# A change to a kernel

A Trainium2 kernel in raw Bass. Each change is traced through the code before it is run; then its result is given, and at the end why.

## The inputs

The reference program's inputs, by name, type and shape:

~~~text
L0_attn_hidden_states: float32 [2, 512, 512]
L0_attn_qkv_w: float32 [512, 1536]
L0_attn_qkv_b: float32 [1536]
L0_attn_out_w: float32 [512, 512]
L0_attn_out_b: float32 [512]
L0_ffn_W_gate: float32 [1376, 512]
L0_ffn_W_up: float32 [1376, 512]
L0_ffn_W_down: float32 [512, 1376]
L1_attn_Win: float32 [64, 512]
L1_attn_bin: float32 [64]
L1_attn_ln1_w: float32 [4, 64]
L1_attn_ln1_b: float32 [4, 64]
L1_attn_phz_re: float32 [4, 64]
L1_attn_phz_im: float32 [4, 64]
L1_attn_lc_re: float32 [4, 64]
L1_attn_lc_im: float32 [4, 64]
L1_attn_sc_lin: float32 [4, 64]
L1_attn_ln2_w: float32 [4, 64]
L1_attn_ln2_b: float32 [4, 64]
L1_attn_W1: float32 [4, 256, 64]
L1_attn_b1: float32 [4, 256]
L1_attn_W2: float32 [4, 64, 256]
L1_attn_b2: float32 [4, 64]
L1_attn_lnl_w: float32 [64]
L1_attn_lnl_b: float32 [64]
L1_attn_Wout: float32 [512, 64]
L1_attn_bout: float32 [512]
L1_ffn_w_gate: float32 [8, 170, 64]
L1_ffn_w_up: float32 [8, 170, 64]
L1_ffn_w_down: float32 [8, 64, 170]
~~~

## The kernel

This version passes the check below. Parts that the changes do not touch are left out, as marked.

~~~python
import numpy as np
import concourse.bass as bass
from concourse import mybir
f32 = mybir.dt.float32
f32r = mybir.dt.float32r
bf16 = mybir.dt.bfloat16
ALU = mybir.AluOpType
ACT = mybir.ActivationFunctionType
AX = mybir.AxisListType
P = 128
B, S, E, H = 2, 512, 512, 32
D = E // H
NT = S // P
KC = E // P
FC = 11
GROUPS = 8
PAIRS = 16
EPS = 1e-5
MASK_L, MASK_R = 163.0, 408.0
DEPTH, C1, F1 = 4, 64, 256
OCT, H8 = 8, 170
HID1 = OCT * H8
# ... lines 23 to 70 left out
    for kc in range(KC):
# ... lines 72 to 81 left out
    for kc in range(KC):
        at["ctxf", kc] = len(at)
    return at
TURN = turn_order()
TURNS = len(TURN)
assert TURNS % 2 == 0
U_QKV, U_FFN, U_DOWN, U_OUT = 0, 12, 12 + 2 * FC, 12 + 3 * FC
UNITS = U_OUT + KC
RAW, SPLIT = 4, 5
W_GATE, W_UP, W_DOWN = range(3)
FLAT = OCT * H8 * C1 // P
HCOLS = FC * P
# ... lines 94 to 100 stand in the diff
        out += [("hid", b, f, m, half) for f in range(FC) for m in range(2) for half in range(2)]
        out += [("down", b, pr, f) for pr in range(2) for f in range(FC)]
    return out
def steps1():
    items = items1()
    seq, n = [], 0
    def take(k):
        nonlocal n
        for _ in range(k):
# ... lines 110 to 116 stand in the diff
        for name, k in (LAYER[0:4] if q % 2 == 0 else LAYER[4:]):
# ... lines 118 to 123 left out
    take(len(items))
    return seq
# ... lines 126 to 143 stand in the diff
        size = int(np.prod(shape[1:])) * (2 if dt == bf16 else 4)
        if offset is None:
            offset = at[0]
            at[0] += (size + 31) // 32 * 32
        return nc.alloc_sbuf_tensor_at(name, shape, dt, offset=BASE + offset)
    BASE = (nc.sbuf_base + 31) // 32 * 32
    ident = sb("ident", [P, P], f32)
# ... lines 151 to 157 left out
    out_bias = sb("out_bias", [P, E], f32)
    half = sb("half", [P, 8], f32)
# ... lines 160 to 170 left out
    X = sb("X", [P, NT, E], f32)
    o_xn = at[0]
    XNh = sb("XNh", [P, KC, S], f32r)
    XNl = sb("XNl", [P, KC, S], f32r)
    o_qk = at[0]
    QK = [sb(f"QK{t}", [P, GROUPS, NT, 64], f32) for t in range(2)]
    TS = [sb(f"TS{t}", [P, 16, 64], f32r) for t in range(2)]
# ... lines 178 to 184 left out
    o_pt = at[0]
    PT = [sb(f"PT{n}", [P, 2560], f32) for n in range(3)]
    o_h = at[0]
    HT = sb("HT", [P, FC, S], f32)
    o_work = at[0]
    CU = sb("CU", [P, 512], f32)
    raw = [sb(f"raw{n}", [P, 512], f32) for n in range(RAW)]
    Wh = [sb(f"Wh{n}", [P, 512], f32r) for n in range(SPLIT)]
# ... lines 193 to 195 left out
    sS = sb("sS", [P, 512], f32)
    nm = sb("nm", [P, 2, 8], f32)
    stat = sb("stat", [P, NT, 6], f32)
    mv = sb("mv", [P, NT, 2], f32)
    vep = sb("vep", [P, NT], f32)
# ... lines 201 to 207 stand in the diff
    hsh = [sb(f"hsh{n}", [P, S], f32r, offset=o_stack + 4096 * n) for n in range(2)]
    hsl = [sb(f"hsl{n}", [P, S], f32r, offset=o_stack + 4096 * n + 2048) for n in range(2)]
    CTh = sb("CTh", [P, KC, S], f32r, offset=o_p)
    CTl = sb("CTl", [P, KC, S], f32r, offset=o_p + 8192)
# ... lines 212 to 215 left out
    wm = [sb(f"wm{w}", [P, FLAT], f32r, offset=o_p + 2720 * (12 + w)) for w in range(3)]
    TG = sb("TG", [P, KC, HCOLS], f32r, offset=o_qk)
# ... lines 218 to 224 stand in the diff
    TAB = [sb(f"TAB{n}", [P, 2, S], f32, offset=o_stack + 8192 + 4096 * n) for n in range(2)]
# ... lines 226 to 229 left out
    woT = sb("woT", [P, E], f32, offset=o_bias)
    bout = sb("bout", [P, E], f32, offset=o_bias + 2048)
    sel = sb("sel", [8, NT, P], f32, offset=o_bias + 4096)
# ... lines 233 to 238 stand in the diff
    ve1 = sb("ve1", [P, 8], f32, offset=o_work + 34816)
    rs1 = sb("rs1", [P, 8], f32, offset=o_work + 34816 + 32)
    rT = sb("rT", [8, P], f32, offset=o_work + 34816 + 64)
    winR = sb("winR", [P, KC, 192], f32, offset=o_h + 0)
    winH = sb("winH", [P, KC, 192], f32r, offset=o_h + 3072)
# ... lines 244 to 249 stand in the diff
    tr = [bank(f"tr{n}") for n in range(2)]
    cx = bank("cx")
# ... lines 252 to 257 stand in the diff
    MU = [w_, v_, xc, xs]
    def sem(name):
        return nc.alloc_semaphore(name)
    const_in = sem("const_in")
    x_in = sem("x_in")
    mask_ready = sem("mask_ready")
    x2_stored = sem("x2_stored")
    raw_in = [sem(f"raw_in{n}") for n in range(RAW)]
    hi_done = sem("hi_done")
    unit_ready = sem("unit_ready")
    down_used = sem("down_used")
    ones_set = sem("ones_set")
    stats = sem("stats")
    mv_ready = sem("mv_ready")
    eps_added = sem("eps_added")
    rstd_ready = sem("rstd_ready")
    xn_ready = sem("xn_ready")
    turned = sem("turned")
    tr_free = [sem(f"tr_free{n}") for n in range(2)]
    xh_ready = sem("xh_ready")
# ... lines 278 to 288 left out
    pv_done = sem("pv_done")
# ... lines 290 to 295 left out
    o_ready = sem("o_ready")
    s_out = sem("s_out")
    dtanh = sem("dtanh")
    comb = sem("comb")
# ... lines 300 to 307 left out
    tern_stored = sem("tern_stored")
# ... lines 309 to 328 stand in the diff
    decay_ready = sem("decay_ready")
    tab_step = sem("tab_step")
    proj_ready = sem("proj_ready")
# ... lines 332 to 364 left out
    scale_ready = sem("scale_ready")
# ... lines 366 to 376 stand in the diff
        return t.bitcast(f32)
    FU = 12 + 2 * FC
    def unit_free(n):
        b, u = divmod(n, UNITS)
        if u < U_FFN:
            return f_ready, FU * b + 4 * (u // KC) + 4
        if u < U_DOWN:
# ... lines 384 to 393 stand in the diff
        @block.sync
        def _(sp):
            for dst, src in ((ident[:, :], A["ident"]), (rope[:, :, :, :], A["rope"]),
                             (tb[:, 0:2 * P], A["mask"])):
# ... lines 398 to 415 stand in the diff
                        sp.wait_ge(unit_ready, n - RAW + 1)
                    sp.dma_start(raw[n % RAW][:, :], w_d[u]).then_inc(raw_in[n % RAW], 16)
                    if b == 0 and u == 4:
                        for w in range(3):
                            sp.dma_start(wc[w][:, :], A["tern_w"][w]).then_inc(wc_in, 16)
# ... lines 421 to 455 stand in the diff
                sp.dma_start(out[b, i], X2[b][:, i, :]).then_inc(out_stored, 16)
            sp.wait_ge(out_stored, 16 * B * NT)
        @block.gpsimd
        def _(pool):
# ... lines 460 to 469 stand in the diff
# ... lines 470 to 491 left out
            def polar():
# ... lines 493 to 515 left out
# ... lines 516 to 529 stand in the diff
# ... lines 530 to 536 left out
                for j in range(PAIRS):
# ... lines 538 to 542 left out
                    done = max(done, upto)
                for n in range(done, UNITS):
# ... lines 545 to 566 stand in the diff
                nc.gpsimd.tensor_scalar(TAB[l % 2][:, :, 0], ph[:, 4:6, l], 1.0, 0.0, mult, add).then_inc(tab_step, 1)
            def table_double(l, e):
# ... lines 569 to 571 left out
                nc.gpsimd.tensor_scalar(tabA[:, :, 0:m], T[:, :, 0:m], T[:, 0, m - 1:m], 1.0, mult, mult).then_inc(tab_step, 1)
                nc.gpsimd.tensor_scalar(tabB[:, :, 0:m], T[:, :, 0:m], T[:, 1, m - 1:m], 1.0, mult, mult).then_inc(tab_step, 1)
# ... lines 574 to 584 stand in the diff
            for n_step, step in enumerate(STEPS1):
                if step[0] == "item":
                    _, n, it = step
                    nxt = items1()[n + AHEAD] if n + AHEAD < len(items1()) else None
                    if nxt and nxt[0] == "down":
# ... lines 590 to 592 left out
                        nc.gpsimd.tensor_tensor(hsL[d % HS][:, :], H1[:, f, 256 * pr:256 * pr + 256], F32(hsH[d % HS][:, :]),
                                                sub).then_inc(hs1_ready, 1)
# ... lines 595 to 600 stand in the diff
                    nc.gpsimd.tensor_tensor(rs1[:, :], ve1[:, :], half[:, :], ALU.pow).then_inc(rs_ready, 1)
                elif step[0] == "centre" and step[1] % 2 == 1 and step[1] // 2 + 2 < DEPTH:
# ... lines 603 to 605 left out
        def _(pe):
            def turn(b, key, blocks):
                n = TURNS * b + TURN[key]
                if n >= 2:
                    pe.wait_ge(tr_free[n % 2], n // 2)
                for c, src in enumerate(blocks):
                    m = nc.tensor.transpose(tr[n % 2][:, c * P:(c + 1) * P], src, ident[:, :])
                m.then_inc(turned, 1)
            def passes(acc, lh, ll, rh, rl, first, last):
                nc.tensor.matmul(acc, lh, rh, start=first, stop=False)
                nc.tensor.matmul(acc, ll, rh, start=False, stop=False)
                return nc.tensor.matmul(acc, lh, rl, start=False, stop=last)
# ... lines 618 to 630 left out
# ... lines 631 to 648 stand in the diff
                            if n == 0:
                                pe.wait_ge(*copied(b, ("xn", kc)))
# ... lines 651 to 657 left out
                for s in range(SLOTS):
                    if score_in(s):
                        j, i = score_in(s)
# ... lines 661 to 666 stand in the diff
# ... lines 667 to 707 left out
                    if pv_in(s) and pv_in(s)[1] < NT:
# ... lines 709 to 721 left out
                        if kt == NT - 1:
                            m.then_inc(pv_done, 1)
# ... lines 724 to 763 stand in the diff
                    lhs = T[:, kc, f * P:(f + 1) * P]
                    nc.tensor.matmul(fb[mm][:, :], lhs, xh[:, kc, :], start=kc == 0, stop=False)
# ... lines 766 to 768 left out
# ... lines 769 to 775 stand in the diff
                for t in range(2):
                    c = slice(t * P, (t + 1) * P)
# ... lines 778 to 780 left out
            for step in STEPS1:
                kind = step[0]
                if kind == "item":
                    it = step[2]
                    if it[0] == "hid":
# ... lines 786 to 796 stand in the diff
# ... lines 797 to 853 left out
        def _(act):
            def copy_out(n, dst):
                act.wait_ge(turned, n + 1)
                return nc.scalar.activation(dst, tr[n % 2][:, :], ACT.Copy)
            def stack_out(b, g, i):
# ... lines 859 to 871 stand in the diff
# ... lines 872 to 876 left out
                for s in range(SLOTS):
# ... lines 878 to 899 left out
                    if down_in(s) is not None:
                        f = down_in(s)
                        act.wait_ge(*hidden(b, 2 * f + 1))
# ... lines 903 to 908 stand in the diff
                        if i == 0 and gp >= 3:
                            act.wait_ge(pv_done, (gp - 3) // 2 + 1)
                        n = TURNS * b + TURN["p", j, i]
                        copy_out(n, PT[gp % 3][:, 512 * i:512 * i + 512]).then_inc(tr_free[n % 2], 1)
                    if pv_in(s) and pv_in(s)[1] == NT:
                        g = pv_in(s)[0]
                        act.wait_ge(pv_done, GROUPS * b + g + 1)
# ... lines 916 to 941 stand in the diff
                    _, n, it = step
# ... lines 943 to 958 left out
                    if it[0] == "down" and it[3] == FC - 1:
                        _, b, pr, f = it
                        act.wait_ge(d1_used, down_number(b, pr, f) + 1)
                        for t in range(2):
                            n = 2 * (2 * b + pr) + t
                            act.wait_ge(g1_free, 2 * FC * (b + 1))
# ... lines 965 to 970 stand in the diff
                    nc.scalar.activation(sq_[:, :], sc[0][:, :], ACT.Square).then_inc(sq_ready, 1)
                    nc.scalar.activation(dS[:, :], sc[0][:, :], ACT.Copy).then_inc(ds_ready, 1)
# ... lines 973 to 995 left out
        def _(dve):
            def minus_hi(n, dst, hi):
                nc.vector.tensor_tensor(dst, tr[n % 2][:, :], F32(hi), ALU.subtract).then_inc(tr_free[n % 2], 1)
            def stack_out(b, g, i):
# ... lines 1000 to 1002 left out
                nc.vector.tensor_copy((QS, KS)[t][g % 2][:, p, :], tr[n % 2][:, :]).then_inc(tr_free[n % 2], 1)
# ... lines 1004 to 1025 stand in the diff
                    nc.vector.tensor_scalar(theta[:, 0, :], cx[:, 0:3], mean, 0.5, ALU.mult, ALU.mult).then_inc(theta_ready, 1)
# ... lines 1027 to 1068 left out
                for s in range(SLOTS):
# ... lines 1070 to 1114 left out
                    if turn_in(s) and turn_in(s)[1] not in T_BY_ACT:
# ... lines 1116 to 1121 left out
                        n = TURNS * b + TURN["p", j, i]
# ... lines 1123 to 1137 stand in the diff
                    dve.wait_ge(comb, 3 * n + 1)
                    dve.wait_ge(s_out, n + 1)
                    nc.vector.tensor_tensor(ab[:, :], ab[:, :], sS[:, :], ALU.mult).then_inc(comb, 1)
# ... lines 1141 to 1146 stand in the diff
            def step_done(ins):
# ... lines 1148 to 1173 stand in the diff
            nc.vector.tensor_scalar(hb1v[:, :], b1v[:, :], 0.5, None, ALU.mult).then_inc(vecs_ready, 1)
# ... lines 1175 to 1181 left out
            for step in STEPS1:
                kind = step[0]
                if kind == "item":
# ... lines 1185 to 1200 left out
                    if it[0] == "down" and it[3] == FC - 1:
                        _, b, pr, f = it
                        for t in range(2):
                            n = 2 * (2 * b + pr) + t
                            dve.wait_ge(d1_tanh, n + 1)
                            if b == 1:
# ... lines 1207 to 1212 stand in the diff
                elif kind == "var":
# ... lines 1214 to 1265 left out
                elif kind == "mlpout":
                    l = step[1] // 2
                    dve.wait_ge(o1_ready, l + 1)
                    dve.wait_ge(hb_ready, l + 1)
# ... lines 1270 to 1275 stand in the diff
                dve.wait_ge(s1_free, t + 1)
# ... lines 1277 to 1286 left out
def constants():
    half = D // 2
# ... lines 1289 to 1295 left out
    return {
        "ident": np.eye(P, dtype=np.float32),
        "rope": rope.astype(np.float32),
# ... lines 1299 to 1304 stand in the diff
    x = np.asarray(inputs["L0_attn_hidden_states"]).reshape(B, NT, P, E)
# ... lines 1306 to 1308 left out
        for kc in range(KC):
# ... lines 1310 to 1324 left out
    win = np.zeros((P, KC, 192), np.float32)
# ... lines 1326 to 1346 left out
    A = {name: nc.dram_tensor(name, a.shape, mybir.dt.from_np(a.dtype), kind="ExternalInput").ap() for name, a in arrays.items()}
# ... lines 1348 to 1351 left out
~~~

## The check

Each version is built for the chip and then run in the instruction-level simulator with its race detector on. The run must end, and the outputs must be finite and agree with the reference within bounds. A version can fail by a data race, a semaphore race, a deadlock, NaN or inf, wrong values, a read of memory that it has not written, or a refusal by the build. The simulator fills memory that was never written with NaN and refuses most reads of bytes that still belong to an earlier tile. The race detector takes semaphore waits and drains, with what follows from them, as order. Queue order serves between TensorE's matmuls and transposes, except in the row-tile case below; on another engine it does not order a compute instruction's write after an earlier compute instruction's read, whatever the distance. It also counts as data races, when nothing orders them, two engines on one PSUM bank and 32-partition quadrant, reads included; two matmuls from different row tiles of one tiling mode into one bank and quadrant; and two Pool instructions in which different Q7 cores both read or both write the same 16 partitions, the cores being counted from each operand's start partition. A wait on an engine's compute instruction covers its earlier compute instructions. Most reads of SBUF or PSUM bytes last written under another tensor's name are refused, padding included.

## Change 1, to the kernel above

~~~diff
--- before.py
+++ after.py
@@ -94,7 +94,7 @@
 SIGN = oct_signs()
 LAYER = [("centre", 1), ("var", 3), ("rsT", 1), ("spread", 7), ("centre", 1), ("var", 3), ("rsT", 1), ("spread", 2),
          ("mlp", 2), ("mlp", 2), ("mlpout", 1)]
-FIRST_ITEMS = 6
+FIRST = [("norm", 4), ("rows", 2), ("turn", 4)]
 def items1():
     out = []
     for b in range(B):
@@ -110,7 +110,9 @@
             if n < len(items):
                 seq.append(("item", n, items[n]))
                 n += 1
-    take(FIRST_ITEMS)
+    for name, k in FIRST:
+        seq.append((name,))
+        take(k)
     seq.append(("proj",))
     take(1)
     for q in range(2 * DEPTH + 1):
@@ -126,18 +128,10 @@
 def seq_count(seq, name, q):
     return sum(1 for x in seq if x[0] == name and x[1] == q)
 STEPS1 = steps1()
+DOWN_HI = [5 * PAIRS - 4 + n for n in range(FC + KC)]
 AHEAD, HS = 2, 4
 def down_number(b, pr, f):
     return FC * (2 * b + pr) + f
-def down_segments():
-    out = []
-    for i in range(OCT):
-        r, end = i * H8, (i + 1) * H8
-        while r < end:
-            n = min(end, (r // P + 1) * P) - r
-            out.append((i, r // P, r % P, r - i * H8, n))
-            r += n
-    return out
 def program(nc, A, out, stop_after_block0=False):
     at = [0]
     def sb(name, shape, dt, offset=None):
@@ -201,7 +195,9 @@
     rstd = sb("rstd", [P, NT], f32)
     rinv = sb("rinv", [P, 16], f32)
     assert BASE + at[0] <= nc.sbuf_usable_end, at[0]
-    xn = sb("xn", [P, NT, E], f32, offset=o_h)
+    xn_first = sb("xn_first", [P, NT, E], f32, offset=o_h)
+    xn_later = sb("xn_later", [P, NT, E], f32, offset=o_pt)
+    XB = sb("XB", [P, NT, E], f32, offset=o_pt + 8192)
     rx = [sb(f"rx{n}", [P, E], f32, offset=o_h + 8192 + 2048 * n) for n in range(2)]
     r1 = [sb(f"r1{n}", [P, E], f32, offset=o_h + 12288 + 2048 * n) for n in range(2)]
     r2 = sb("r2", [P, E], f32, offset=o_h + 16384)
@@ -218,7 +214,6 @@
     TU = sb("TU", [P, KC, HCOLS], f32r, offset=o_qk + 22528)
     TD = sb("TD", [P, FC, E], f32r, offset=o_h)
     H1 = sb("H1", [P, FC, S], f32, offset=o_pt)
-    xn1 = sb("xn1", [P, NT, E], f32, offset=o_pt)
     w1T = sb("w1T", [P, DEPTH, F1], f32, offset=o_pt + 22528)
     w2T = sb("w2T", [P, DEPTH, 2, C1], f32, offset=o_pt + 22528 + 4096)
     X20 = sb("X20", [P, NT, E], f32, offset=o_stack)
@@ -233,6 +228,7 @@
     Ds = [sb(f"Ds{b}", [P, NT, E], f32, offset=(o_xn, o_p)[b]) for b in range(B)]
     wk = [sb(f"wk{n}", [P, S], f32, offset=o_work + 2048 * n) for n in range(13)]
     wk12b = sb("wk12b", [P, S], f32, offset=o_bias + 6144)
+    xn_last = sb("xn_last", [P, NT, E], f32, offset=o_work)
     h_, hb_, sq_, dS, y_, tz, z_, y2, xc, xs, w_, v_, st_ = wk
     hsH = [sb(f"hsH{n}", [P, 2 * P], f32r, offset=o_work + 26624 + 2048 * n) for n in range(HS)]
     hsL = [sb(f"hsL{n}", [P, 2 * P], f32r, offset=o_work + 26624 + 2048 * n + 1024) for n in range(HS)]
@@ -244,6 +240,7 @@
     winL = sb("winL", [P, KC, 192], f32r, offset=o_h + 6144)
     XN1 = [(XNh, XNl), (XMh, XMl)]
     X2 = [X20, X]
+    NORM = [(X, xn_first, XN1[0]), (XB, xn_later, XN1[0]), (XB, xn_later, XN1[0]), (X, xn_last, XN1[1])]
     def bank(name):
         return nc.alloc_psum_tensor(name, [P, 512], f32)
     sc = [bank(f"sc{n}") for n in range(3)]
@@ -252,6 +249,7 @@
     fb = [bank(f"fb{n}") for n in range(2)]
     dn = [sc[0], sc[1], sc[2], fb[0]]
     ob = [fb[1], cx]
+    OUT_TILES = (3, 0, 1, 2)
     dn1 = [sc[2], cx]
     MT, MZ = [tz, z_], [y_, dS]
     t1, ab1 = st_, wk12b
@@ -309,20 +307,15 @@
     small_in = sem("small_in")
     small1_in = sem("small1_in")
     x20_in = sem("x20_in")
+    xb_in = sem("xb_in")
+    arranged = sem("arranged")
+    out_used = sem("out_used")
     wout_in = sem("wout_in")
-    mv1 = sem("mv1")
-    stats1 = sem("stats1")
-    eps1 = sem("eps1")
-    rstd1 = sem("rstd1")
-    xn1_ready = sem("xn1_ready")
-    xh1_ready = sem("xh1_ready")
     win_hi = sem("win_hi")
     win_ready = sem("win_ready")
     tg_in = sem("tg_in")
     tu_in = sem("tu_in")
     td_in = sem("td_in")
-    pads_set = sem("pads_set")
-    td_pad = sem("td_pad")
     vecs_ready = sem("vecs_ready")
     ph_step = sem("ph_step")
     polar_ready = sem("polar_ready")
@@ -366,11 +359,28 @@
     x_d, w_d, qkvb_d, outb_d = A["x"], A["w0"], A["qkv_b"], A["out_b"]
     x2_d = out if stop_after_block0 else nc.dram_tensor("x2_scratch", (B, NT, P, E), f32, kind="Internal").ap()
     tern_d = [nc.dram_tensor(f"tern{w}", (2, P * FLAT), f32, kind="Internal").ap() for w in range(3)]
-    def block_of(w, i, k, rows, width, first=0):
-        return (0 if SIGN[i, k] > 0 else P * FLAT) + (i ^ k) * rows * width + first * width
-    def signed_loads(w):
-        pairs = [[block_of(w, 2 * kc + x, k, C1, H8) for x in range(2)] for kc in range(KC) for k in range(OCT)]
-        return sum(1 if o1 > o0 else 2 for o0, o1 in pairs)
+    arr_d = [nc.dram_tensor(f"arranged{w}", shape, f32, kind="Internal").ap() for w, shape in
+             enumerate(((E, HCOLS), (E, HCOLS), (HCOLS, E)))]
+    def block_of(w, i, k, rows, width):
+        return (0 if SIGN[i, k] > 0 else P * FLAT) + (i ^ k) * rows * width
+    def arrangement():
+        out = []
+        for w in (W_GATE, W_UP, W_DOWN):
+            rows, width = (C1, H8) if w != W_DOWN else (H8, C1)
+            pitch = OCT * width if w == W_DOWN else HCOLS
+            for i in range(OCT):
+                for k in range(0, OCT, 2):
+                    o0, o1 = (block_of(w, i, k + x, rows, width) for x in range(2))
+                    src = bass.AP(tensor=tern_d[w].tensor, offset=o0, ap=[[width, rows], [o1 - o0, 2], [1, width]])
+                    dst = bass.AP(tensor=arr_d[w].tensor, offset=i * rows * pitch + k * width,
+                                  ap=[[pitch, rows], [width, 2], [1, width]])
+                    out.append((dst, src))
+            if w == W_DOWN:
+                out.append((arr_d[w][HID1:, :], A["zeros"].rearrange("(p n) -> p n", n=E)))
+            else:
+                out.append((arr_d[w][:, HID1:], A["zeros"].rearrange("(p n) -> p n", p=E)))
+        return out
+    ARRANGE = arrangement()
     def wide(ap, n):
         return ap.unsqueeze(1).broadcast_to([P, n, ap.shape[-1]])
     def F32(t):
@@ -384,10 +394,15 @@
             return f_ready, FU * b + 12 + u - U_FFN + 1
         if u < U_OUT:
             return down_used, FC * b + u - U_DOWN + 1
-        return o_ready, NT * (b + 1)
+        return out_used, KC * b + u - U_OUT + 1
+    def hi_by_act(n):
+        u = n % UNITS
+        return u < U_FFN or u >= U_DOWN
     def copied(b, key):
         n = TURNS * b + TURN[key]
         return tr_free[n % 2], n // 2 + 1
+    def norm_use(k, kc):
+        return TURNS * k + TURN["xn", kc] if k <= B else TURNS * B + KC + kc
     def hidden(b, w):
         return f_free, FU * b + 12 + w + 1
     with nc.Block() as block:
@@ -398,18 +413,9 @@
                 sp.dma_start(dst, src).then_inc(const_in, 16)
             sp.dma_start(qkv_bias[:, :], qkvb_d.partition_broadcast(P)).then_inc(const_in, 16)
             sp.dma_start(out_bias[:, :], outb_d.partition_broadcast(P)).then_inc(const_in, 16)
-            def signed_blocks(w, T, done):
-                for kc in range(KC):
-                    for k in range(OCT):
-                        o0, o1 = (block_of(w, 2 * kc + x, k, C1, H8) for x in range(2))
-                        for first, n, step in ((0, 2, o1 - o0),) if o1 > o0 else ((0, 1, 1), (1, 1, 1)):
-                            src = bass.AP(tensor=tern_d[w].tensor, offset=(o0, o1)[first], ap=[[step, n], [H8, C1], [1, H8]])
-                            rows = slice(64 * first, 64 * (first + n))
-                            sp.dma_start(F32(T[rows, kc, k * H8:(k + 1) * H8]), src).then_inc(done, 16)
+            copies = list(ARRANGE)
+            sp.dma_start(X[:, :, :], x_d[0].rearrange("t p e -> p t e")).then_inc(x_in, 16)
             for b in range(B):
-                if b:
-                    sp.wait_ge(x2_stored, 16 * b)
-                sp.dma_start(X[:, :, :], x_d[b].rearrange("t p e -> p t e")).then_inc(x_in, 16)
                 for u in range(UNITS):
                     n = b * UNITS + u
                     if n >= RAW:
@@ -421,35 +427,27 @@
                         for dst, src in ((centre_m[:, :], A["centre"]), (seq_mean[:, :], A["seq_mean"]), (vec[:, :], A["vec"]),
                                          (b1v[:, :], A["b1v"])):
                             sp.dma_start(dst, src).then_inc(small_in, 16)
-                    if b == B - 1 and u == U_DOWN + 2 and not stop_after_block0:
-                        sp.wait_ge(*copied(b, ("stack", GROUPS - 1, 3)))
-                        sp.wait_ge(*copied(b, ("stack", GROUPS - 1, 2)))
-                        sp.wait_ge(tern_stored, 96)
-                        signed_blocks(W_GATE, TG, tg_in)
-                if b == B - 1 and not stop_after_block0:
-                    sp.wait_ge(pv_done, GROUPS * B)
-                    for dst, src in ((w1T[:, :, :], A["w1T"]), (w2T[:, :, :, :], A["w2T"]), (woT[:, :], A["woT"]),
-                                     (sel[:, :, :], A["sel"]), (bout[:, :], A["bout"].partition_broadcast(P))):
-                        sp.dma_start(dst, src).then_inc(small1_in, 16)
-                    sp.wait_ge(*copied(b, ("ctxf", KC - 2)))
-                    sp.wait_ge(*copied(b, ("ctxf", KC - 1)))
-                    signed_blocks(W_UP, TU, tu_in)
-                    sp.wait_ge(down_used, FC * B)
-                    sp.dma_start(X20[:, :, :], x2_d[0].rearrange("t p e -> p t e")).then_inc(x20_in, 16)
-                    sp.dma_start(winR[:, :, :], A["win"]).then_inc(wout_in, 16)
-                    break
-                sp.wait_ge(comb, 3 * NT * (b + 1))
-                sp.dma_start(x2_d[b].rearrange("t p e -> p t e"), X[:, :, :]).then_inc(x2_stored, 16)
+                    if b == 0 and U_FFN + 4 <= u < U_DOWN:
+                        if u == U_FFN + 4:
+                            sp.wait_ge(tern_stored, 96)
+                        for _ in range(6):
+                            if copies:
+                                sp.dma_start(*copies.pop(0)).then_inc(arranged, 16)
+                    if b == 1 and u == 8:
+                        sp.wait_ge(comb, 3 * NT)
+                        sp.dma_start(x2_d[0].rearrange("t p e -> p t e"), X[:, :, :]).then_inc(x2_stored, 16)
+                    if b == 1 and u == U_FFN:
+                        sp.wait_ge(x2_stored, 16)
+                        sp.dma_start(X[:, :, :], x_d[1].rearrange("t p e -> p t e")).then_inc(x_in, 16)
+            assert not copies
             if stop_after_block0:
+                sp.wait_ge(comb, 3 * NT * B)
+                sp.dma_start(x2_d[1].rearrange("t p e -> p t e"), X[:, :, :]).then_inc(x2_stored, 16)
                 sp.wait_ge(x2_stored, 16 * B)
                 return
+            sp.wait_ge(arranged, 16 * len(ARRANGE))
             sp.wait_ge(proj_ready, 1)
-            sp.wait_ge(td_pad, 1)
-            for i, c, p0, d0, rows in down_segments():
-                for k in range(0, OCT, 2):
-                    o0, o1 = (block_of(W_DOWN, i, k + x, H8, C1, d0) for x in range(2))
-                    src = bass.AP(tensor=tern_d[W_DOWN].tensor, offset=o0, ap=[[C1, rows], [o1 - o0, 2], [1, C1]])
-                    sp.dma_start(F32(TD[p0:p0 + rows, c, k * C1:(k + 2) * C1]).rearrange("p (a o) -> p a o", a=2), src).then_inc(td_in, 16)
+            sp.dma_start(F32(TD[:, :, :]), arr_d[W_DOWN].rearrange("(c p) e -> p c e", p=P)).then_inc(td_in, 16)
             for t in range(B * NT):
                 b, i = divmod(t, NT)
                 sp.wait_ge(fin, 3 * (t + 1))
@@ -460,10 +458,11 @@
             nc.gpsimd.memset(half[:, :], -0.5).then_inc(ones_set, 1)
             nc.gpsimd.memset(V[:, :, :], 1.0).then_inc(ones_set, 1)
             def split(n):
-                pool.wait_ge(raw_in[n % RAW], 16 * (n // RAW + 1))
-                if n >= SPLIT:
-                    pool.wait_ge(*unit_free(n - SPLIT))
-                nc.gpsimd.tensor_scalar(Wh[n % SPLIT][:, :], raw[n % RAW][:, :], 1.0, 0.0, ALU.mult, ALU.add).then_inc(hi_done, 1)
+                if not hi_by_act(n):
+                    pool.wait_ge(raw_in[n % RAW], 16 * (n // RAW + 1))
+                    if n >= SPLIT:
+                        pool.wait_ge(*unit_free(n - SPLIT))
+                    nc.gpsimd.tensor_scalar(Wh[n % SPLIT][:, :], raw[n % RAW][:, :], 1.0, 0.0, ALU.mult, ALU.add).then_inc(hi_done, 1)
                 pool.wait_ge(hi_done, n + 1)
                 nc.gpsimd.tensor_tensor(Wl[n % SPLIT][:, :], raw[n % RAW][:, :], F32(Wh[n % SPLIT][:, :]),
                                         ALU.subtract).then_inc(unit_ready, 1)
@@ -516,14 +515,15 @@
                 step(nc.gpsimd.tensor_tensor(t[4], t[4], t[8], add))
                 nc.gpsimd.tensor_tensor(t[5], im, t[2], mult).then_inc(polar_ready, 1)
                 pool.wait_ge(polar_ready, 1)
+            def norm_rstd(k):
+                pool.wait_ge(mv_ready, NT * (k + 1))
+                nc.gpsimd.tensor_scalar(vep[:, :], mv[:, :, 1], EPS, 1.0, ALU.add, ALU.mult).then_inc(eps_added, 1)
+                pool.wait_ge(eps_added, k + 1)
+                nc.gpsimd.tensor_tensor(rstd[:, :], vep[:, :], half[:, 0:NT], ALU.pow).then_inc(rstd_ready, 1)
+            pool.wait_ge(ones_set, 2)
+            norm_rstd(0)
             for b in range(B):
                 u0 = UNITS * b
-                pool.wait_ge(mv_ready, NT * (b + 1))
-                nc.gpsimd.tensor_scalar(vep[:, :], mv[:, :, 1], EPS, 1.0, ALU.add, ALU.mult).then_inc(eps_added, 1)
-                pool.wait_ge(eps_added, b + 1)
-                if b == 0:
-                    pool.wait_ge(ones_set, 2)
-                nc.gpsimd.tensor_tensor(rstd[:, :], vep[:, :], half[:, 0:NT], ALU.pow).then_inc(rstd_ready, 1)
                 for n in range(0, 5):
                     split(u0 + n)
                 for t in range(2):
@@ -545,22 +545,11 @@
                     split(u0 + n)
                 if b == 0:
                     polar()
+                if not (stop_after_block0 and b):
+                    norm_rstd(b + 1)
             if stop_after_block0:
                 return
             mult, add, sub = ALU.mult, ALU.add, ALU.subtract
-            pool.wait_ge(*copied(B - 1, ("ctxf", KC - 2)))
-            pool.wait_ge(*copied(B - 1, ("ctxf", KC - 1)))
-            nc.gpsimd.memset(F32(TG[:, :, HID1:]).bitcast(mybir.dt.uint32), 0).then_inc(pads_set, 1)
-            nc.gpsimd.memset(F32(TU[:, :, HID1:]).bitcast(mybir.dt.uint32), 0).then_inc(pads_set, 1)
-            pool.wait_ge(wout_in, 16)
-            nc.gpsimd.tensor_scalar(winH[:, :, :], winR[:, :, :], 1.0, 0.0, mult, add).then_inc(win_hi, 1)
-            pool.wait_ge(win_hi, 1)
-            nc.gpsimd.tensor_tensor(winL[:, :, :], winR[:, :, :], F32(winH[:, :, :]), sub).then_inc(win_ready, 1)
-            for b in range(B):
-                pool.wait_ge(mv1, NT * (b + 1))
-                nc.gpsimd.tensor_scalar(vep[:, :], mv[:, :, 1], EPS, 1.0, add, mult).then_inc(eps1, 1)
-                pool.wait_ge(eps1, b + 1)
-                nc.gpsimd.tensor_tensor(rstd[:, :], vep[:, :], half[:, 0:NT], ALU.pow).then_inc(rstd1, 1)
             def table_start(l):
                 if l >= 2:
                     pool.wait_ge(h_ready1, 1 + 2 * (l - 2) + 1)
@@ -574,11 +563,14 @@
                 pool.wait_ge(tab_step, base + 2)
                 nc.gpsimd.tensor_tensor(T[:, 0, m:2 * m], tabA[:, 0, 0:m], tabB[:, 1, 0:m], sub).then_inc(tab_step, 1)
                 nc.gpsimd.tensor_tensor(T[:, 1, m:2 * m], tabB[:, 0, 0:m], tabA[:, 1, 0:m], add).then_inc(tab_step, 1)
+            pool.wait_ge(turned, TURNS * (B - 1) + TURN["p", PAIRS - 1, 4] + 1)
             table_start(0)
             for e in range(9):
                 table_double(0, e)
-            pool.wait_ge(proj_ready, 1)
-            nc.gpsimd.memset(F32(TD[:, FC - 1, :]).bitcast(mybir.dt.uint32), 0).then_inc(td_pad, 1)
+            pool.wait_ge(wout_in, 16)
+            nc.gpsimd.tensor_scalar(winH[:, :, :], winR[:, :, :], 1.0, 0.0, mult, add).then_inc(win_hi, 1)
+            pool.wait_ge(win_hi, 1)
+            nc.gpsimd.tensor_tensor(winL[:, :, :], winR[:, :, :], F32(winH[:, :, :]), sub).then_inc(win_ready, 1)
             todo = []
             for x in range(1, 2):
                 todo += [(x, -1)] + [(x, e) for e in range(9)]
@@ -595,6 +587,8 @@
                     if todo:
                         l, e = todo.pop(0)
                         table_start(l) if e < 0 else table_double(l, e)
+                elif step[0] == "norm":
+                    norm_rstd(3)
                 elif step[0] == "var":
                     q = step[1]
                     pool.wait_ge(ve_ready, q + 1)
@@ -631,18 +625,27 @@
             pe.wait_ge(ones_set, 2)
             pe.wait_ge(asum_ready, 3)
             nc.tensor.matmul(cx[:, 0:3], V[:, 0, 0:P], asum[:, :], start=True, stop=True).then_inc(tot_ready, 1)
+            def norm_turn(k):
+                pe.wait_ge(xn_ready, NT * (k + 1))
+                for kc in range(KC):
+                    n = norm_use(k, kc)
+                    if n >= 2:
+                        pe.wait_ge(tr_free[n % 2], n // 2)
+                    for t in range(NT):
+                        m = nc.tensor.transpose(tr[n % 2][:, t * P:(t + 1) * P], NORM[k][1][:, t, kc * P:(kc + 1) * P], ident[:, :])
+                    m.then_inc(turned, 1)
+            norm_turn(0)
             for b in range(B):
                 f0 = FU * b
-                for kc in range(KC):
-                    pe.wait_ge(xn_ready, NT * (b + 1))
-                    turn(b, ("xn", kc), [xn[:, t, kc * P:(kc + 1) * P] for t in range(NT)])
-                if b:
-                    pe.wait_ge(comb, 3 * NT * b)
                 for t in range(3):
                     for i in range(NT):
                         n = 4 * t + i
                         if n >= 2:
                             pe.wait_ge(f_free, f0 + n - 1)
+                        elif b and n == 0:
+                            pe.wait_ge(comb, 3 * NT * (b - 1) + 1)
+                        elif b:
+                            pe.wait_ge(s_out, NT * b - 1)
                         for kc in range(KC):
                             if i == 0:
                                 pe.wait_ge(unit_ready, UNITS * b + U_QKV + 4 * t + kc + 1)
@@ -661,6 +664,8 @@
                         g, n = j // 2, 5 * PAIRS * b + s
                         if n == 0:
                             pe.wait_ge(mask_ready, 2)
+                        elif s == 0:
+                            pe.wait_ge(comb, 3 * NT * b)
                         if i == 0:
                             for x in range(4):
                                 pe.wait_ge(*copied(b, ("stack", g, x)))
@@ -724,40 +729,42 @@
                 for kc in range(KC):
                     pe.wait_ge(*copied(b, ("ctx", GROUPS - 1)))
                     turn(b, ("ctxf", kc), [CN[:, t, kc * P:(kc + 1) * P] for t in range(NT)])
-                for i in range(NT):
-                    if i >= 2:
-                        pe.wait_ge(s_out, NT * b + i - 1)
+                for first in (0, 2):
+                    if first:
+                        if not (stop_after_block0 and b):
+                            norm_turn(b + 1)
+                        pe.wait_ge(s_out, NT * b + 2)
                     for kc in range(KC):
-                        if i == 0:
+                        if not first:
                             pe.wait_ge(*copied(b, ("ctxf", kc)))
                             pe.wait_ge(unit_ready, UNITS * b + U_OUT + kc + 1)
                         wh, wl = unit(b, U_OUT + kc)
-                        c = slice(i * P, (i + 1) * P)
-                        m = passes(ob[i % 2][:, :], CTh[:, kc, c], CTl[:, kc, c], wh[:, :], wl[:, :], kc == 0, kc == KC - 1)
-                        if kc == KC - 1:
+                        for x in range(2):
+                            i = OUT_TILES[first + x]
+                            c = slice(i * P, (i + 1) * P)
+                            m = passes(ob[x][:, :], CTh[:, kc, c], CTl[:, kc, c], wh[:, :], wl[:, :], kc == 0, kc == KC - 1)
+                            if kc == KC - 1 and x == 0:
+                                m.then_inc(o_ready, 1)
+                        if first:
+                            m.then_inc(out_used, 1)
+                        elif kc == KC - 1:
                             m.then_inc(o_ready, 1)
             if stop_after_block0:
                 return
-            for b in range(B):
-                for kc in range(KC):
-                    n = TURNS * B + KC * b + kc
-                    pe.wait_ge(xn1_ready, NT * (b + 1))
-                    pe.wait_ge(tr_free[n % 2], n // 2)
-                    for t in range(NT):
-                        m = nc.tensor.transpose(tr[n % 2][:, t * P:(t + 1) * P], xn1[:, t, kc * P:(kc + 1) * P], ident[:, :])
-                    m.then_inc(turned, 1)
             def hidden_item(n, b, f, mm, halfway):
                 u = 2 * (FC * b + f) + mm
                 if halfway == 0:
                     if u >= 2:
                         pe.wait_ge(g1_free, u - 1)
+                    elif mm == 0:
+                        pe.wait_ge(comb, 3 * NT * (B - 1) + 1)
+                    else:
+                        pe.wait_ge(s_out, NT * B - 1)
                     if b == 0 and f == 0:
-                        pe.wait_ge((tg_in, tu_in)[mm], 16 * signed_loads((W_GATE, W_UP)[mm]))
-                        pe.wait_ge(pads_set, 2)
-                        pe.wait_ge(comb, 3 * NT * B)
+                        pe.wait_ge((tg_in, tu_in)[mm], 16 * KC)
                     if f == 0 and mm == 0:
                         for x in range(2):
-                            last = TURNS * B + KC * b + 2 + x
+                            last = norm_use(B + b, 2 + x)
                             pe.wait_ge(tr_free[last % 2], last // 2 + 1)
                 T, (xh, xl) = (TG, TU)[mm], XN1[b]
                 for kc in range(2 * halfway, 2 * halfway + 2):
@@ -769,7 +776,7 @@
             def down_item(b, pr, f):
                 d = down_number(b, pr, f)
                 if d == 0:
-                    pe.wait_ge(td_in, 16 * 4 * len(down_segments()))
+                    pe.wait_ge(td_in, 16)
                 if f == 0 and d:
                     pe.wait_ge(ds1_ready, 2 * (2 * b + pr))
                 pe.wait_ge(hs1_ready, d + 1)
@@ -786,11 +793,13 @@
                         hidden_item(step[1], *it[1:])
                     else:
                         down_item(*it[1:])
+                elif kind == "turn":
+                    norm_turn(3)
                 elif kind == "proj":
                     pe.wait_ge(win_ready, 1)
                     pe.wait_ge(comb, 3 * NT * B)
                     for x in range(2):
-                        last = TURNS * B + KC + 2 + x
+                        last = norm_use(3, 2 + x)
                         pe.wait_ge(tr_free[last % 2], last // 2 + 1)
                     for b in range(B):
                         cols = slice(64 * (1 - b), 64 * (1 - b) + P)
@@ -859,13 +868,26 @@
                 t, p = divmod(i, 2)
                 n = TURNS * b + TURN["stack", g, i]
                 copy_out(n, (QS, KS)[t][g % 2][:, p, :]).then_inc(tr_free[n % 2], 1)
+            def load_rows(w, T, done, chunks):
+                for kc in chunks:
+                    act.dma_start(F32(T[:, kc, :]), arr_d[w][kc * P:(kc + 1) * P, :]).then_inc(done, 16)
             act.wait_ge(wc_in, 48)
             for w in range(3):
                 nc.scalar.activation(wa[w][:, :], wc[w][:, :], ACT.Abs, accum_out=asum[:, w:w + 1]).then_inc(asum_ready, 1)
+            def norm_hi(k):
+                for kc in range(KC):
+                    copy_out(norm_use(k, kc), NORM[k][2][0][:, kc, :]).then_inc(xh_ready, 1)
+            def split_hi(n):
+                act.wait_ge(raw_in[n % RAW], 16 * (n // RAW + 1))
+                if n >= SPLIT:
+                    act.wait_ge(*unit_free(n - SPLIT))
+                act.wait_ge(hi_done, n)
+                nc.scalar.activation(Wh[n % SPLIT][:, :], raw[n % RAW][:, :], ACT.Copy).then_inc(hi_done, 1)
+            norm_hi(0)
+            split_hi(0)
             for b in range(B):
-                for kc in range(KC):
-                    n = TURNS * b + TURN["xn", kc]
-                    copy_out(n, XNh[:, kc, :]).then_inc(xh_ready, 1)
+                for u in range(1, U_FFN):
+                    split_hi(UNITS * b + u)
                 for i in (0, 2):
                     stack_out(b, 0, i)
                 if b == 0:
@@ -903,6 +925,9 @@
                         if f >= 2:
                             act.wait_ge(down_used, FC * b + f - 1)
                         nc.scalar.activation(hsh[f % 2][:, :], HT[:, f, :], ACT.Copy).then_inc(hs_hi, 1)
+                    for u in range(U_DOWN, UNITS):
+                        if s == DOWN_HI[u - U_DOWN]:
+                            split_hi(UNITS * b + u)
                     if turn_in(s) and turn_in(s)[1] in T_BY_ACT:
                         j, i = turn_in(s)
                         gp = PAIRS * b + j
@@ -916,26 +941,43 @@
                         if g:
                             act.wait_ge(turned, TURNS * b + TURN["ctx", g - 1] + 1)
                         nc.scalar.activation(CU[:, :], cx[:, :], ACT.Copy).then_inc(cu_ready, 1)
+                        if g == GROUPS - 1 and not (stop_after_block0 and b):
+                            if b:
+                                act.wait_ge(x2_stored, 16)
+                            act.dma_start(XB[:, :, :], (x2_d[0] if b else x_d[1]).rearrange("t p e -> p t e")).then_inc(xb_in, 16)
+                            if b:
+                                load_rows(W_UP, TU, tu_in, range(KC - 1))
+                                for dst, src in ((w1T[:, :, :], A["w1T"]), (w2T[:, :, :, :], A["w2T"]), (woT[:, :], A["woT"]),
+                                                 (sel[:, :, :], A["sel"]), (bout[:, :], A["bout"].partition_broadcast(P))):
+                                    act.dma_start(dst, src).then_inc(small1_in, 16)
+                    if b == B - 1 and s == 5 * PAIRS and not stop_after_block0:
+                        act.wait_ge(*copied(b, ("stack", GROUPS - 1, 3)))
+                        act.wait_ge(arranged, 16 * len(ARRANGE))
+                        load_rows(W_GATE, TG, tg_in, range(KC))
                 for kc in range(KC):
                     copy_out(TURNS * b + TURN["ctxf", kc], CTh[:, kc, :]).then_inc(ct_hi, 1)
+                if b == B - 1 and not stop_after_block0:
+                    act.wait_ge(turned, TURNS * b + TURN["ctxf", KC - 1] + 1)
+                    load_rows(W_UP, TU, tu_in, [KC - 1])
                 act.wait_ge(down_used, FC * (b + 1))
-                for i in range(NT):
-                    if i == 0:
+                if b == B - 1 and not stop_after_block0:
+                    act.dma_start(winR[:, :, :], A["win"]).then_inc(wout_in, 16)
+                    act.dma_start(X20[:, :, :], x2_d[0].rearrange("t p e -> p t e")).then_inc(x20_in, 16)
+                for x, i in enumerate(OUT_TILES):
+                    if x == 0:
                         act.wait_ge(*hidden(b, 2 * FC - 2))
                     else:
-                        act.wait_ge(comb, 3 * (NT * b + i - 1) + 1)
+                        act.wait_ge(comb, 3 * (NT * b + x - 1) + 1)
                     nc.scalar.activation(tb[:, :], dn[i][:, :], ACT.Tanh, scale=0.25).then_inc(dtanh, 1)
+                    if x == 1 and not (stop_after_block0 and b):
+                        norm_hi(b + 1)
+                        if b < B - 1:
+                            split_hi(UNITS * (b + 1))
                 if b == 0:
                     act.wait_ge(polar_ready, 1)
                     nc.scalar.activation(decay[:, :], ph[:, 7, :], ACT.Tanh).then_inc(decay_ready, 1)
             if stop_after_block0:
                 return
-            for b in range(B):
-                for kc in range(KC):
-                    n = TURNS * B + KC * b + kc
-                    if n == TURNS * B + KC:
-                        act.wait_ge(o_ready, NT * B)
-                    copy_out(n, XN1[b][0][:, kc, :]).then_inc(xh1_ready, 1)
             for step in STEPS1:
                 kind = step[0]
                 if kind == "item":
@@ -965,6 +1007,9 @@
                             if n:
                                 act.wait_ge(ds1_ready, n)
                             nc.scalar.activation(t1[:, :], dn1[t][:, :], ACT.Tanh, scale=scales[:, 1:2]).then_inc(d1_tanh, 1)
+                elif kind == "turn":
+                    act.wait_ge(out_used, KC * B)
+                    norm_hi(3)
                 elif kind == "centre":
                     q = step[1]
                     act.wait_ge(ctr_ready, q + 1)
@@ -1004,22 +1049,32 @@
             dve.wait_ge(const_in, 80)
             nc.vector.tensor_copy(maskL[:, :], tb[:, 0:P]).then_inc(mask_ready, 1)
             nc.vector.tensor_copy(maskR[:, :], tb[:, P:2 * P]).then_inc(mask_ready, 1)
+            def norm_stats(k):
+                if k in (1, 2):
+                    dve.wait_ge(xb_in, 16 * k)
+                elif k == 0:
+                    dve.wait_ge(x_in, 16)
+                if k:
+                    dve.wait_ge(xn_ready, NT * k)
+                for t in range(NT):
+                    nc.vector.bn_stats(stat[:, t, :], NORM[k][0][:, t, :]).then_inc(stats, 1)
+                for t in range(NT):
+                    dve.wait_ge(stats, NT * k + t + 1)
+                    nc.vector.bn_aggr(mv[:, t, :], stat[:, t, :]).then_inc(mv_ready, 1)
+            def norm_rows(k):
+                dve.wait_ge(mv_ready, NT * (k + 1))
+                dve.wait_ge(rstd_ready, k + 1)
+                for t in range(NT):
+                    nc.vector.tensor_scalar(NORM[k][1][:, t, :], NORM[k][0][:, t, :], mv[:, t, 0:1], rstd[:, t:t + 1],
+                                            ALU.subtract, ALU.mult).then_inc(xn_ready, 1)
+            def norm_lo(k):
+                for kc in range(KC):
+                    dve.wait_ge(xh_ready, KC * k + kc + 1)
+                    minus_hi(norm_use(k, kc), NORM[k][2][1][:, kc, :], NORM[k][2][0][:, kc, :])
+            norm_stats(0)
+            norm_rows(0)
+            norm_lo(0)
             for b in range(B):
-                dve.wait_ge(x_in, 16 * (b + 1))
-                for t in range(NT):
-                    nc.vector.bn_stats(stat[:, t, :], X[:, t, :]).then_inc(stats, 1)
-                for t in range(NT):
-                    dve.wait_ge(stats, NT * b + t + 1)
-                    nc.vector.bn_aggr(mv[:, t, :], stat[:, t, :]).then_inc(mv_ready, 1)
-                dve.wait_ge(mv_ready, NT * (b + 1))
-                dve.wait_ge(rstd_ready, b + 1)
-                for t in range(NT):
-                    nc.vector.tensor_scalar(xn[:, t, :], X[:, t, :], mv[:, t, 0:1], rstd[:, t:t + 1],
-                                            ALU.subtract, ALU.mult).then_inc(xn_ready, 1)
-                for kc in range(KC):
-                    n = TURNS * b + TURN["xn", kc]
-                    dve.wait_ge(xh_ready, KC * b + kc + 1)
-                    minus_hi(n, XNl[:, kc, :], XNh[:, kc, :])
                 if b == 0:
                     dve.wait_ge(tot_ready, 1)
                     mean = 1.0 / (OCT * H8 * C1)
@@ -1123,15 +1178,20 @@
                         dve.wait_ge(turned, n + 1)
                         nc.vector.tensor_copy(PT[gp % 3][:, 512 * i:512 * i + 512], tr[n % 2][:, :])\
                             .then_inc(tr_free[n % 2], 1)
+                more = not (stop_after_block0 and b)
                 for kc in range(KC):
                     dve.wait_ge(ct_hi, KC * b + kc + 1)
                     minus_hi(TURNS * b + TURN["ctxf", kc], CTl[:, kc, :], CTh[:, kc, :])
-                for i in range(NT):
-                    n = NT * b + i
-                    dve.wait_ge(o_ready, n + 1)
+                if more:
+                    norm_stats(b + 1)
+                    norm_rows(b + 1)
+                dve.wait_ge(x_in, 16 * (b + 1))
+                for x, i in enumerate(OUT_TILES):
+                    n = NT * b + x
+                    dve.wait_ge(*((o_ready, 3 * b + x + 1) if x < 3 else (out_used, KC * (b + 1))))
                     if n:
                         dve.wait_ge(comb, 3 * n)
-                    nc.vector.tensor_tensor(sS[:, :], ob[i % 2][:, :], out_bias[:, :], ALU.add).then_inc(s_out, 1)
+                    nc.vector.tensor_tensor(sS[:, :], ob[x % 2][:, :], out_bias[:, :], ALU.add).then_inc(s_out, 1)
                     dve.wait_ge(dtanh, n + 1)
                     nc.vector.scalar_tensor_tensor(out=ab[:, :], in0=tb[:, :], scalar=1.0, in1=dn[i][:, :],
                                                    op0=ALU.add, op1=ALU.mult).then_inc(comb, 1)
@@ -1141,6 +1201,8 @@
                     dve.wait_ge(comb, 3 * n + 2)
                     nc.vector.scalar_tensor_tensor(out=X[:, i, :], in0=ab[:, :], scalar=0.25, in1=X[:, i, :],
                                                    op0=ALU.mult, op1=ALU.add).then_inc(comb, 1)
+                    if x == 1 and more:
+                        norm_lo(b + 1)
             if stop_after_block0:
                 return
             steps = [0]
@@ -1148,26 +1210,7 @@
                 steps[0] += 1
                 ins.then_inc(conv_step, 1)
                 dve.wait_ge(conv_step, steps[0])
-            dve.wait_ge(x20_in, 16)
             dve.wait_ge(comb, 3 * NT * B)
-            for b in range(B):
-                if b:
-                    dve.wait_ge(rstd1, b)
-                for t in range(NT):
-                    nc.vector.bn_stats(stat[:, t, :], X2[b][:, t, :]).then_inc(stats1, 1)
-                for t in range(NT):
-                    dve.wait_ge(stats1, NT * b + t + 1)
-                    nc.vector.bn_aggr(mv[:, t, :], stat[:, t, :]).then_inc(mv1, 1)
-                dve.wait_ge(mv1, NT * (b + 1))
-                dve.wait_ge(rstd1, b + 1)
-                if b:
-                    dve.wait_ge(xh1_ready, KC)
-                for t in range(NT):
-                    nc.vector.tensor_scalar(xn1[:, t, :], X2[b][:, t, :], mv[:, t, 0:1], rstd[:, t:t + 1],
-                                            ALU.subtract, ALU.mult).then_inc(xn1_ready, 1)
-                for kc in range(KC):
-                    dve.wait_ge(xh1_ready, KC * b + kc + 1)
-                    minus_hi(TURNS * B + KC * b + kc, XN1[b][1][:, kc, :], XN1[b][0][:, kc, :])
             nc.vector.tensor_scalar(hln[:, :], vec[:, V_LN1:V_LN1 + 8], 0.5, None, ALU.mult).then_inc(vecs_ready, 1)
             nc.vector.tensor_scalar(hscl[:, :], vec[:, V_SCL:V_SCL + 4], 0.5, None, ALU.mult).then_inc(vecs_ready, 1)
             nc.vector.tensor_scalar(init[:, 0, :], vec[:, V_LRE:V_LRE + 4], 2.0, None, ALU.mult).then_inc(vecs_ready, 1)
@@ -1207,6 +1250,12 @@
                                 dve.wait_ge(proj_ready, 1)
                             nc.vector.scalar_tensor_tensor(out=Ds[b][:, 2 * pr + t, :], in0=t1[:, :], scalar=1.0, in1=dn1[t][:, :],
                                                            op0=ALU.add, op1=ALU.mult).then_inc(ds1_ready, 1)
+                elif kind == "norm":
+                    norm_stats(3)
+                elif kind == "rows":
+                    norm_rows(3)
+                elif kind == "turn":
+                    norm_lo(3)
                 elif kind == "proj":
                     dve.wait_ge(proj_ready, 1)
                     nc.vector.tensor_scalar(h_[:, :], sc[0][:, :], vec[:, V_BIN:V_BIN + 1], None, ALU.add).then_inc(h_ready1, 1)
@@ -1270,6 +1319,7 @@
                     nc.vector.scalar_tensor_tensor(out=h_[:, :], in0=tr[1][:, :], scalar=0.5, in1=hb_[:, :],
                                                    op0=ALU.mult, op1=ALU.add).then_inc(h_ready1, 1)
             s1 = [z_, tz]
+            dve.wait_ge(x20_in, 16)
             dve.wait_ge(ds1_ready, 2 * NT)
             for t in range(B * NT):
                 b, i = divmod(t, NT)
@@ -1299,6 +1349,7 @@
         "centre": np.kron(np.eye(B), np.eye(C1) - 1.0 / C1).astype(np.float32),
         "seq_mean": (np.kron(np.eye(B), np.ones((C1, 1))) / C1).astype(np.float32),
         "sel": np.stack([[np.repeat(np.arange(B) + 2 * t == r, C1) for t in range(NT)] for r in range(8)]).astype(np.float32),
+        "zeros": np.zeros((HCOLS - HID1) * E, np.float32),
         "mask": np.concatenate([np.eye(P) * MASK_L, np.triu(np.ones((P, P)), 1) * MASK_R], 1).astype(np.float32),
     }
 def layout(inputs):
~~~

### Trace

1. Hunks in order.
 - `FIRST` replaces `FIRST_ITEMS`: steps norm, 4 items, rows, 2, turn, 4, proj, so 10 items precede proj.
 - `DOWN_HI` is added; `down_segments` goes.
 - Buffers: `xn_first` (o_h), `xn_later` (o_pt), `XB` (o_pt+8192), `xn_last` (o_work); `xn` and `xn1` go.
 - `NORM`, `OUT_TILES`; new semaphores `xb_in`, `arranged`, `out_used`; DRAM `arranged0..2` with `arrangement()`.
 - SP: 6 copies per unit, X reload at b=1, one TD load. Pool: high halves only for FFN units; `norm_rstd`. PE: `norm_turn`, output projection in tile pairs. ACT: `split_hi`, `norm_hi`, and DMAs. DVE: norm_stats/rows/lo. A `zeros` constant.

2. Counts of `arrangement()`. HID1=1360, HCOLS=1408, pad 48. Each weight gives 8·4 copies plus one pad copy: 33, so 99. The issue window `U_FFN + 4 <= u < U_DOWN` is u=16..33, 18 units of 6 = 108 slots. `assert not copies` holds. Gate pad: `arr_d[w][:, HID1:]` is 512×48; zeros hold 48·512=24576, viewed (512,48). Down pad: rows 1360..1407 × 512, viewed (48,512). Both fit. W_DOWN destination pitch is 8·64=512=E. The pairs read o1−o0 as a possibly negative step in DRAM; the removed code allowed that for W_DOWN but split W_GATE and W_UP when o1<o0. The earlier split concerned a pair over x along i mapped to partitions (dim 0). Here the step is dim 1, as in the removed down load, whose `ap=[[C1, rows], [o1 - o0, 2], [1, C1]]` had no sign test. A negative step therefore occurs in the same dimension position as in printed passing code. The address stays in range: the smaller block is ≥0 and the larger inside 2·P·FLAT.

3. Does SP's wait at u=16 `tern_stored, 96` stall the rest? The ternary stores depend on wc, wa and asum work whose lines are partly left out. That producer is on lines left out, probably in DVE's `b == 0` prologue, early. SP needs `unit_ready >= n-RAW+1` before unit 16, so unit 12. A producer placed before the slot loop on DVE closes it, since units 0..11 feed only the QKV part.

4. PE order at the start. `norm_turn(0)` follows `tot_ready`; turns use `norm_use(0,kc)=TURN["xn",kc]`, presumably 0..3. DVE emits stats, rows, then lo, then waits tot_ready. Pool `norm_rstd(0)` waits mv_ready 4. ACT `norm_hi(0)` then `split_hi(0)`: wait hi_done 0. Then for b=0 u=1..11, `split_hi(u)`.

5. Deadlock check on ACT units 1..11: split_hi(5) waits `unit_free(0)` = `f_ready, 4`. f_ready is counted per QKV output t; PE posts groups n=0..11 and waits `f_free` n−1 from n=2. Who drains f banks for QKV? Lines 878 to 899 and 1027 to 1068 are left out. If ACT drained them after its prologue, ACT would wait on itself. ACT's prologue goes from the hi copy straight to `stack_out(b, 0, i)`, so QKV is drained elsewhere (DVE evidently). unit_free(0..3) needs f_ready 4: PE tile t=0 passes need units 0..3. Units 8..11 need `unit_free` 3..6, up to f_ready 8. Pool needs hi_done for `unit_ready`, in n order, and its split n=0..4 comes before other work. Consistent. stack_out(0,0) needs turns after DVE's rope work, and Pool's other work is after five splits; ACT stuck in split_hi(11) waits f_ready 8, reachable when Pool splits 4..7; Pool's interleaving `for t in range(2)` is left out but works with n order.

6. Count of hi_done. Pool's FFN split increments hi_done without waiting for hi_done ≥ n, but it comes after its own `wait_ge(hi_done, n)` on n−1. ACT waits hi_done ≥ n before incrementing to n+1. So values are unique: waiting on `hi_done, n+1` is exact.

7. Is DOWN_HI safe? `5*PAIRS-4+n`, n=0..14: slots 76..90. ACT must reach slot 90; SLOTS is not printed. The down units use hidden work at `down_in(s)`, left out. split_hi(34) waits unit_free(29) = f_ready 12+u−12+1=30, an FFN unit, and hi_done ≥ 34, i.e. Pool's FFN splits finished. At slot 76, with the last score slot 79, the hidden unit it waits for is computed in an earlier slot; the schedule is unseen. Slot 81 handles unit 39, needing down_used 1 (unit 34 is down 0). If `down_in` starts at about slot 78 or later the ordering matters: ACT's down hs copy for f=0 must come before slot 81's wait. `split_hi` comes after `down_in` in one slot. The distance is SPLIT=5, and the constant ties to it: slot 76+n. down f must have run at slot ≤ 76+f+5. The printed lines neither show it nor contradict it.

8. Output units: unit_free for U_OUT = `out_used, KC*b+u-U_OUT+1`. Who asks? split_hi(UNITS+0) asks `unit_free(UNITS-5)`: UNITS−5 = 34+11+4−5 = unit 44, a down unit (U_DOWN=34, U_OUT=45). Closed. Unit n=49+1 asks unit 45: out_used 1, issued in the second pass. ACT issues `split_hi(UNITS*(b+1))` after x==1, then ACT's x=2,3, then u=1... of block 1. PE second pass, first=2, waits `s_out, NT*b+2`, DVE x=0,1, then norm_lo, x=2.

9. Deadlock at this point: PE first pass posts o_ready 1 at x=0 and 2 at x=1. DVE x=0 waits o_ready 1, s_out 1, dtanh 1, comb 2; x=1 likewise; then norm_lo(1) waits xh_ready. ACT: Tanh x=0, x=1 (comb 1), then norm_hi(1) waits turned from PE `norm_turn(1)`. PE norm_turn(1) waits `xn_ready 8`, produced by norm_rows before the loop. rstd from Pool `norm_rstd(1)` at the end of its block loop. PE kc=2 waits tr_free on minus_hi kc=0, which ACT xh and DVE norm_lo deliver. It drains. PE second pass waits s_out 2, done. o_ready count: 1, 2, then one for x==0 of the second pass: 3 per block, DVE's `3*b+x+1`. x=3 waits `out_used KC*(b+1)`. Matches.

10. tr turn numbering: norm_use(1,kc) = TURNS + TURN["xn"], after ctxf, which ends block 0. norm_use(2) = 2·TURNS + TURN["xn",kc]; `k <= B` with k=2 needs TURN["xn",kc]=kc. k=3: TURNS·B+KC+kc. The `turned` counts follow in PE order. tr parity is even. Proj waits norm_use(3,2+x). Good.

11. Data at o_pt: PT is 3·10240=30720 bytes; xn_later 0..8191, XB 8192..16383. XB load by ACT at g==7 follows `pv_done, GROUPS*b+g+1`: PE has finished the PT reads of this block. PT writes by ACT and DVE precede pv_done transitively. Block 1's PT write: `gp>=3` waits pv_done (gp−3)//2+1; at gp=16, pv_done 7, nothing about xn_later being read by norm_turn(1). ACT's PT write follows `turned` for a later turn, a PE completion, hence after norm_turn(1). XB reads by DVE norm_rows(1) precede xn_ready, which PE awaited before norm_turn. Ordered.

12. H1 at o_pt (22528 bytes) covers xn_later and XB for k=2, and w1T lies at 22528. H1's first writes wait for g1 from PE hidden items, which come after norm_turn(2). Closed. The name check: H1 is written before read. small1_in loads w1T/w2T at o_pt+22528 after pv_done 16: fine. `woT`, `bout`, `sel` go to o_bias..., whose alias is qkv_bias; the old code also loaded them after pv_done 16. out_bias is separate.

13. TU at o_qk+22528, 4·5632 bytes: kc 0..2 end at o_qk+39424, kc=3 ends at 45056. QK is 2·8192=16384, TS 2·4096, then further lines left out. The old TU waited for copied ctxf; the new loads for kc<3 start at pv_done 16 plus `act.wait_ge(turned, TURNS*b+TURN["ctx",6]+1)`. Only the last chunk waits `ctxf` turned, suggesting CN lies at or above 39424. The lines left out (178 to 184) hold that layout. The load at b=1 also comes before `arranged` is waited.

14. Does the early TU load read arranged DRAM before it is written? On ACT: `if b: load_rows(W_UP, TU, tu_in, range(KC - 1))` inside the `pv_in(s)[1] == NT` branch at g==7, reading `arr_d[W_UP]`. ACT's wait `act.wait_ge(arranged, 16 * len(ARRANGE))` sits in the later block `s == 5 * PAIRS`, which in program text comes after, within the same slot or an earlier slot. When is g=7's pv final? pv for g=7 needs PT of pairs 14 and 15, whose turns follow scores in slots up to 79. Score slots run five per pair, or 80, so turn of the last score is after slot 79 and pv of group 7 later still; its `[1] == NT` end slot exceeds 80. So s==80 is reached first and the wait covers it. TG at s==80 waits stack copy 3; the removed pair 3 and 2 was for both engines.

15. TG at o_qk..22527 covers QK and part of TS. The new load waits `copied(b, ("stack",7,3))` (the DVE half), while (7,2) is ACT's own copy. Is ACT's own copy ordered before ACT's DMA? The stack copy reads `tr` and writes QS/KS, not TG; the last TS readers are the PE transposes, ended by `turned`, which ACT awaited in copy_out. So TS is free. QK writes by rope on DVE and QK reads on Pool precede the PE transposes of TS. Closed.

16. XNh is overwritten by norm_hi(k) at block end; its readers, PE FFN passes, precede down_used awaited by ACT. Ds[0] aliases o_xn: written at ds1 after hidden items of b=0. XN1[1] = XMh/XMl, whose offset is unseen (226 to 229); the old guard before writing was `o_ready, NT*B`; the new one is `out_used, KC*B`, which covers all passes. XNl likewise is written by DVE minus_hi after xh_ready.

17. xn_last at o_work (8192 bytes) covers CU, raw0..2 and starts raw; `wk` alias. `norm_rows(3)` writes after the rows step, waiting mv_ready 16 and rstd_ready 4. Readers of raw: Pool splits of the last units, ACT split_hi. Order: unit_ready→PE→out→... DVE waited `out_used KC*B` at x=3. That covers raw and CU. wk0..3 are h_, hb_, sq_, dS, first written at proj by DVE: `h_` written after `proj_ready`, after PE norm_turn(3). dS by ACT later. But `MZ=[y_, dS]`, `MT=[tz,z_]` are unused before. hidden-item temporaries on ACT/DVE for items 4..9 are on left-out lines; the older path had 6 items before proj, with tz-like buffers possible in any case.

18. TD at o_h and winR at o_h: winR loads after down_used 22, and TD after `proj_ready`. xn_first at o_h is read by norm_turn(0); HT later. TD pads are now DMAed.

19. X: SP reloads X for block 1 at u=12 after `x2_stored`; the store waits comb 12. DVE waits `x_in, 16*(b+1)` before the residual. norm_stats(1) uses XB. norm_stats(3) reads X after DVE `comb 24`. norm_stats(2): XB from x2_d[0] after `x2_stored 16`, and XB's WAR is covered by norm_turn. The DVE wait `xb_in, 32`. Closed. With x2_stored at SP's u==8 of b=1: SP must wait unit_ready for 8−4 first; ACT split_hi for b=1 u=0..; ACT finishes x=2,3 of block 0 before u≥1, fine.

20. stat/mv/vep WAR: norm_stats(k) waits only `xn_ready, NT*k` for its own reads; Pool's vep read of mv precedes rstd_ready, awaited. rstd is rewritten by Pool after mv_ready of k+1, which DVE issues after xn_ready. vep rewriting waits transitively on rstd_ready. Closed.

21. PSUM. ob=[fb1,cx], dn=[sc0,sc1,sc2,fb0]. PE block 1 QKV into f banks: n==0 waits comb 1 and n==1 waits `s_out, NT*b-1`=3; OUT_TILES (3,0,1,2) frees fb0 (dn[3]) at x=0 by comb 1. Tanh on fb0 precedes comb 1. fb1 is ob[0], last read at x=2, s_out 3. Exact. cx's reader is x=3, s_out 4; score s==0 waits comb 12 and cx follows. Hidden items u=0 and u=1: comb 3·NT·(B−1)+1=13 and s_out 7; same. Down into dn1 = sc2, cx: items before proj are 10, all hid in items1 (44 hid per b). proj waits comb 24. Fine.

22. Table doubling on Pool: TAB at o_stack+8192 now starts after `turned ... ("p",15,4)`, so after scores read the stacks. X20 at o_stack of 8192 bytes loads after down_used. Pool no longer waits ctxf, but TAB does not touch it; hsh at o_stack..8191.

23. Step counts: proj comes after 10 items; the DVE branch has `proj_ready` waits at down and at proj. AHEAD touches only downs. `norm_rstd(3)` on Pool at the norm step waits mv 16 from DVE's norm step, whose X2 data is in X, after comb 24. Pool before STEPS1 waits wout_in and does the tables: progress holds.

24. Weighing. Every printed wait matches its count, and the freed banks fit OUT_TILES. The riskiest new access is the early `load_rows(W_UP, TU, tu_in, range(KC - 1))` into o_qk before ctxf; `pv_done` and the earlier `arranged` wait cover what is printed, and the offset of CN is unseen. The DOWN_HI spacing is the other open place. The forecast is a pass, with a race in these unseen parts as the main alternative.

Verdict before the run: it passes the check (chance of passing: 69 in 100).

### Result

The version deadlocked.

~~~text
DeadlockException: Deadlock detected!
simulate(): machine quiescent with 67 timeline(s) still parked — deadlock:
  core 0 I-1415: parked on SemWait { wait: SyncWait { sync_type: semaphore, id: 145, ant_name: Some("asum_ready"), wait_mode: sem_ge_imm, wait_value: Some(3), wait_reg: None }, receive_overhead_ns: 29 }
  core 0 I-1434: parked on Devi
~~~

## Trying a fix

The first entry parks on `asum_ready` at 3, which is PE's wait before its `tot_ready` matmul; the second entry is cut. ACT posts `asum_ready` only after `act.wait_ge(wc_in, 48)`. SP issues those three loads at `u == 4`, behind `unit_ready` at 4 - RAW + 1 = 1. Pool posts that after `hi_done` 1. Change 1 moved this high half from Pool to ACT's `split_hi(0)`, which follows the `wc_in` wait and `norm_hi(0)`. The ring is ACT, SP, Pool, ACT, and PE starves beside it. A repair must issue the loads without any unit being split. Units 0 to 3 have no wait, so `u == 3` suffices; reordering ACT would also require moving PE's matmul, since `norm_hi(0)` needs PE's turns.

~~~diff
--- before.py
+++ after.py
@@ -422,5 +422,5 @@
                         sp.wait_ge(unit_ready, n - RAW + 1)
                     sp.dma_start(raw[n % RAW][:, :], w_d[u]).then_inc(raw_in[n % RAW], 16)
-                    if b == 0 and u == 4:
+                    if b == 0 and u == 3:
                         for w in range(3):
                             sp.dma_start(wc[w][:, :], A["tern_w"][w]).then_inc(wc_in, 16)
~~~

At unit 3 SP has passed no `unit_ready` wait, so `wc_in` reaches 48, ACT posts `asum_ready` 3, and PE goes on to `norm_turn(0)` and ACT to `split_hi(0)`. The `small_in` loads move with it; counts and space stay. The loads lose their order after Pool's first split, which matters only if an unseen offset overlaps early data. The larger risk is a fault the early stop hid, in the slot spacing or the early `TU` load. Chance of passing: 62 in 100.

The patched version passed the check.

The pass confirms that the three loads issued at unit 3 break the ring; the patched version was not run on a chip. It cures the fault, adds no order and gives up nothing of the change. "reordering ACT would also require moving PE's matmul" is false: another place was `split_hi(0)` alone, ahead of `act.wait_ge(wc_in, 48)`, since it needs only unit 0's raw load. For the same reason "A repair must issue the loads without any unit being split" is false. The pass settles the unseen offsets only as far as the check reaches.

## Why change 1 failed

The deciding rule comes from the code: each queue meets its waits in program order, so a ring of waits across queues can never be met. In the kernel before the change Pool made the high half itself, so its first `unit_ready` needed nothing from ACT. A chip would hang too; the Trainium skill's page on debugging hangs lists an unsatisfiable set of waits as a cause.

The trace in hindsight. Step 4 went wrong: "ACT `norm_hi(0)` then `split_hi(0)`: wait hi_done 0." It began ACT after the printed `act.wait_ge(wc_in, 48)` and did not ask who supplies those 48. It also put PE after `tot_ready` without following `asum_ready` back to ACT.

Step 3 examined SP at u=16 and called the ternary producer early, without running SP's trip at u=4. Its "raw units 4..15 are already issued then" speaks of a moment that never comes, because SP stops before the raw load of unit 4. That trip is printed in the kernel.

Step 5 called the ACT, Pool and PE chain "Consistent" from split_hi(5) onward, although split_hi(0) is never reached. Step 24's "Every printed wait matches its count" concerns counts and says nothing of reachability. It left the spacing of `DOWN_HI` and the early `TU` load open; the patched version keeps both and passed. Step 13's "The load at b=1 also comes before `arranged` is waited" and step 14, which puts that wait first, cannot both hold at run time; the slot functions that decide it are left out.

To carry over. When work moves to another engine's queue, start that queue at its first instruction and follow each wait ahead of the moved work to its producer. Check that none of these producers, such as a load queue throttled on the moved work's result, sits behind that result.
